# A change to a kernel

A Trainium2 kernel in raw Bass for eight cores. Each change is traced through the code before it is run; then its result is given, and at the end why.

## The inputs

From the reference program:

~~~python
kernel_name = 'mk_seq_preln_d1_jaxref_1024_ce47e1'
~~~

The reference program's inputs, by name, type and shape, before any split over the cores:

~~~text
L0_attn_x: float32 [16, 2048, 1024]
L0_attn_Wq: float32 [1024, 1024]
L0_attn_Wk: float32 [1024, 1024]
L0_attn_Wv: float32 [1024, 1024]
L0_attn_Wf1: float32 [1024, 128]
L0_attn_Wf2: float32 [128, 1024]
L0_attn_Wbeta: float32 [1024, 8]
L0_attn_Wog1: float32 [1024, 128]
L0_attn_Wog2: float32 [128, 1024]
L0_attn_norm_w: float32 [1024]
L0_attn_Wo: float32 [1024, 1024]
L0_ffn_w1: float32 [1024, 4096]
L0_ffn_b1: float32 [4096]
L0_ffn_w2: float32 [4096, 1024]
L0_ffn_b2: float32 [1024]
~~~

## The kernel

This version passes the check below. Parts that the changes do not touch are left out, as marked.

~~~python
import numpy as np
import ml_dtypes
from contextlib import ExitStack
import concourse.bass as bass
import concourse.mybir as mybir
from concourse.bass_utils import run_bass_kernel_spmd
F32 = mybir.dt.float32
BF16 = mybir.dt.bfloat16
AF = mybir.ActivationFunctionType
ALU = mybir.AluOpType
BF = ml_dtypes.bfloat16
AX = mybir.AxisListType.X
BATCH, NCORES, SEQ, D, H, HD = 16, 8, 2048, 1024, 8, 128
C, MACRO, FFN = 64, 256, 4096
SEQ_PER_CORE = BATCH // NCORES
NSUB, MACROS_PER_SEQ = MACRO // 128, SEQ // MACRO
NM = SEQ_PER_CORE * MACROS_PER_SEQ
EPS_LN, EPS_K, EPS_RMS = 1e-5, 1e-6, 1e-6
TOK = 128
NMA = SEQ // TOK
U = 32
WEIGHTS = [("Wq", [D, D]), ("Wk", [D, D]), ("Wv", [D, D]),
# ... lines 23 to 26 left out
def build_program():
    nc = bass.Bass("TRN2", target_bir_lowering=False)
    x_h = nc.dram_tensor("x", [SEQ_PER_CORE, SEQ, D], F32, kind="ExternalInput")
    wh = {nm: nc.dram_tensor(nm, shp, F32, kind="ExternalInput") for nm, shp in WEIGHTS}
    out_h = nc.dram_tensor("out", [SEQ_PER_CORE, SEQ, D], F32, kind="ExternalOutput")
    x2_dram = nc.dram_tensor("x2scratch", [SEQ_PER_CORE, SEQ, D], F32, kind="Internal")
    wbf = {nm: nc.dram_tensor(f"wbf_{nm}", [128, 8 * D], BF16, kind="Internal")
           for nm in ("Wq", "Wk", "Wv", "Wo")}
    for nm, shp in (("w1", [D, FFN]), ("w2", [FFN, D])):
        wbf[nm] = nc.dram_tensor(f"wbf_{nm}", shp, BF16, kind="Internal")
# ... lines 37 to 56 left out
    with ExitStack() as ctx:
        def sb(cx, name, shape, dt=F32):
            return cx.enter_context(nc.sbuf_tensor(name, shape, dt))
        def sem(name):
            return ctx.enter_context(nc.semaphore(name))
        PS = [ctx.enter_context(nc.psum_tensor(f"PB{i}", [128, 512], F32)) for i in range(8)]
        ident = sb(ctx, "ident", [128, 128], BF16)
        IDB = ident[:]
        def psb(i):
            return PS[i][:].bitcast(BF16)
        bank_full = [sem(f"bank_full{i}") for i in range(8)]
        bank_read = [sem(f"bank_read{i}") for i in range(8)]
        RING_D, RING_P, RING_C = (0, 1, 2), (3, 4), (5, 6, 7)
        USE, fills, turns = {}, [0] * 8, {}
        def next_bank(ring, *key):
            turn = turns.get(ring, 0)
            turns[ring] = turn + 1
            b = ring[turn % len(ring)]
            fills[b] += 1
            USE[key] = (b, fills[b])
            return b, fills[b]
# ... lines 78 to 82 left out
        d_wv, d_ffn, d_vh, d_x2 = sem("d_wv"), sem("d_ffn"), sem("d_vh"), sem("d_x2")
        a_ln, a_sq, a_lam, a_e, a_dc, a_rv = (sem(n) for n in (
            "a_ln", "a_sq", "a_lam", "a_e", "a_dc", "a_rv"))
        a_s0b, a_ysq, a_rms = (sem(n) for n in ("a_s0b", "a_ysq", "a_rms"))
        v_set, v_wo, v_ln, v_xn, v_cmp, v_lm, v_el, v_t16 = (sem(n) for n in (
            "v_set", "v_wo", "v_ln", "v_xn", "v_cmp", "v_lm", "v_el", "v_t16"))
        v_tr, v_sp, v_t21, v_x64, v_scan, v_c, v_hl = (sem(n) for n in (
            "v_tr", "v_sp", "v_t21", "v_x64", "v_scan", "v_c", "v_hl"))
        g_set, g_mul, g_dec, g_v, g_gate, g_t, g_z = (sem(n) for n in (
            "g_set", "g_mul", "g_dec", "g_v", "g_gate", "g_t", "g_z"))
        with ExitStack() as ca:
            WA = sb(ca, "WA", [128, 8 * D], BF16)
            WB = sb(ca, "WB", [128, 8 * D], BF16)
# ... lines 96 to 117 left out
            NE = 2
            E = [sb(ca, f"E{i}", [128, 8 * (C + 1)]) for i in range(NE)]
# ... lines 120 to 125 left out
            TT = sb(ca, "TT", [128, U * 128], BF16)
            Tn = sb(ca, "Tn", [128, U * 128], BF16)
            Vh = sb(ca, "Vh", [128, U * 128], BF16)
            gate = sb(ca, "gate", [128, 2048], BF16)
            gtmp = sb(ca, "gtmp", [128, 512])
            S0f = sb(ca, "S0f", [128, 16 * HD])
            S0b = sb(ca, "S0b", [128, 16 * HD], BF16)
# ... lines 133 to 137 left out
            R = sb(ca, "R", [128, 16 * 128], BF16)
            W = sb(ca, "W", [128, 16 * 128], BF16)
            RR = sb(ca, "RR", [128, MACRO], BF16)
            rst = sb(ca, "rst", [8, MACRO])
            cc = sb(ca, "cc", [128, 64])
            ceb = sb(ca, "ceb", [128, 32])
            tosteps = sb(ca, "tosteps", [128, 256])
            dcol = sb(ca, "dcol", [128, 64])
# ... lines 146 to 148 left out
            cmpT = gtmp[:].bitcast(BF16)
            def un(t, w):
                return t.rearrange("p (u w) -> p u w", w=w)
            M3, TT3, Tn3, Kt3, B3 = un(Mb, 128), un(TT[:], 128), un(Tn[:], 128), un(Kt[:], 128), un(Bt[:], 128)
# ... lines 153 to 155 left out
            def two_steps(t, lo, n):
                a = t[:]
                return bass.AP(a.tensor, a.offset + lo, [list(a.ap[0]), [C + 1, 8], [1, n], [1, 2]])
# ... lines 159 to 186 left out
            def pe_gate(e, m):
                ob, on = USE["fo", m]
                e.wait_ge(bank_read[ob], on)
                for hp in range(4):
                    b, n = next_bank(RING_D, "gt", m, hp)
                    if n > 1:
                        e.wait_ge(bank_read[b], n - 1)
                    for h2 in range(2):
                        h = 2 * hp + h2
                        t = e.matmul(PS[b][:, h2 * 256:(h2 + 1) * 256], Wog2[:, h * 128:(h + 1) * 128],
                                     foh[m % 2][:, 256:512], start=True, stop=True)
                    t.then_inc(bank_full[b], 1)
# ... lines 199 to 274 left out
            def pe_steps(e, m):
                b, n = next_bank(RING_D, "cs", m)
                e.wait_ge(bank_read[b], n - 1)
                e.wait_ge(v_c, 3 * (m + 1))
                for c in range(2):
                    t = e.matmul(PS[b][:, c * 16:(c + 1) * 16], tosteps[:, c * 128:(c + 1) * 128],
                                 ceb[:, 16:32], start=True, stop=True)
                t.then_inc(bank_full[b], 1)
            def pe_merge(e, m):
# ... lines 284 to 287 left out
                for nm, hp in order:
# ... lines 289 to 293 left out
                    elif nm == "U1":
                        zb, zn = USE["Z1", m, hp]
                        e.wait_ge(bank_read[zb], zn)
                        if hp == 0 and m:
                            e.wait_ge(g_z, m)
                        lhs, rhs = Tn, R
                    elif nm == "Z2":
                        e.wait_ge(v_x64, 4 * m + hp + 1)
                        lhs, rhs = Mb, X64
                    else:
                        zb, zn = USE["Z2", m, hp]
                        e.wait_ge(bank_read[zb], zn)
                        e.wait_ge(v_t21, 4 * m + hp + 1)
                        lhs, rhs = Tn, R
                    for i in range(8):
                        u = 8 * hp + i
                        t = e.matmul(PS[b][:, i * 64:(i + 1) * 64], lhs[:, u * 128:(u + 1) * 128],
                                     rhs[:, u * 64:(u + 1) * 64], start=True, stop=True)
                    t.then_inc(bank_full[b], 1)
            def pe_chain(e, m):
                if m == 0:
                    e.wait_ge(v_set, 3)
                for c in range(2):
                    for g in range(4):
                        b, n = next_bank(RING_C, "R", m, c, g)
                        if n > 1:
                            e.wait_ge(bank_read[b], n - 1)
                        if m or c:
                            e.wait_ge(a_s0b, 4 * (2 * m + c - 1) + g + 1)
                        for i in range(4):
                            a = 4 * g + i
                            u = 2 * a + c
                            t = e.matmul(PS[b][:, i * 128:(i + 1) * 128], Bt[:, u * 128:(u + 1) * 128],
                                         S0b[:, a * 128:(a + 1) * 128], start=True, stop=True)
                        t.then_inc(bank_full[b], 1)
                    for g in range(4):
                        b, n = next_bank(RING_C, "W", m, c, g)
                        e.wait_ge(bank_read[b], n - 1)
                        rb, rn = USE["R", m, c, g]
                        e.wait_ge(bank_read[rb], rn)
                        ub, un_ = USE["U2", m, g]
                        e.wait_ge(bank_read[ub], un_)
                        for i in range(4):
                            a = 4 * g + i
                            u = 2 * a + c
                            t = e.matmul(PS[b][:, i * 128:(i + 1) * 128], TT[:, u * 128:(u + 1) * 128],
                                         R[:, a * 128:(a + 1) * 128], start=True, stop=True)
                        t.then_inc(bank_full[b], 1)
                    for g in range(4):
                        b, n = next_bank(RING_C, "S", m, c, g)
                        e.wait_ge(bank_read[b], n - 1)
                        wb, wn = USE["W", m, c, g]
                        e.wait_ge(bank_read[wb], wn)
                        kb, kn = USE["Kt", m, g]
                        e.wait_ge(bank_read[kb], kn)
                        for i in range(4):
                            a = 4 * g + i
                            u = 2 * a + c
                            t = e.matmul(PS[b][:, i * 128:(i + 1) * 128], Ktm[:, u * 128:(u + 1) * 128],
                                         W[:, a * 128:(a + 1) * 128], start=True, stop=True)
                        t.then_inc(bank_full[b], 1)
                        if g % 2:
                            half = g // 2
                            b, n = next_bank(RING_C, "O", m, c, half)
                            e.wait_ge(bank_read[b], n - 1)
                            for hp in (2 * half, 2 * half + 1):
                                qb, qn = USE["Aq", m, hp]
                                e.wait_ge(bank_read[qb], qn)
                            for i in range(8):
                                a = 8 * half + i
                                u = 2 * a + c
                                e.matmul(PS[b][:, i * 64:(i + 1) * 64], S0b[:, a * 128:(a + 1) * 128],
                                         qd[:, u * 64:(u + 1) * 64], start=True, stop=False)
                                t = e.matmul(PS[b][:, i * 64:(i + 1) * 64], W[:, a * 128:(a + 1) * 128],
                                             Aq[:, u * 64:(u + 1) * 64], start=False, stop=True)
                            t.then_inc(bank_full[b], 1)
            def pe_lt(e, m):
                e.wait_ge(v_xn, 2 * (m + 1))
                for g in range(2):
                    b, n = next_bank(RING_D, "lt", m, g)
                    if n > 1:
                        e.wait_ge(bank_read[b], n - 1)
                    for i in range(8):
                        kk, s = 4 * g + i // 2, i % 2
                        t = e.transpose(psb(b)[:, i * 128:(i + 1) * 128],
                                        xn[:, s * D + kk * 128:s * D + (kk + 1) * 128], IDB)
                    t.then_inc(bank_full[b], 1)
            def pe_rs(e, m):
                b, n = next_bank(RING_D, "rs", m)
                e.wait_ge(bank_read[b], n - 1)
                for h in range(8):
                    e.wait_ge(a_ysq, 4 * m + h // 2 + 1)
                    t = e.matmul(PS[b][:, 0:MACRO], rowsum[:, 127 - h:255 - h],
                                 R[:, h * MACRO:(h + 1) * MACRO], start=(h == 0), stop=(h == 7))
                t.then_inc(bank_full[b], 1)
# ... lines 389 to 412 left out
            def pe_a(e):
                e.wait_ge(d_const, 16 * 6)
                e.wait_ge(v_set, 2)
                pe_lt(e, 0)
                for it in range(-1, NMA):
# ... lines 418 to 434 left out
            def dve_ln(e, m):
# ... lines 436 to 448 left out
                for s in range(2):
                    e.tensor_scalar(xn[:, s * D:(s + 1) * D], xs[:, s * D:(s + 1) * D],
                                    lncol[:, 24 + 2 * s:25 + 2 * s], lncol[:, 30 + s:31 + s],
                                    ALU.subtract, ALU.mult).then_inc(v_xn, 1)
            def dve_lt(e, m):
                for g in range(2):
                    b, n = USE["lt", m, g]
                    e.wait_ge(bank_full[b], n)
                    e.tensor_copy(lnT[:, g * 1024:(g + 1) * 1024], psb(b)).then_inc(bank_read[b], 1)
            def dve_M(e, m):
# ... lines 459 to 462 left out
                for i in range(8):
# ... lines 464 to 466 left out
                    cb = cc[:, 32 * (m % 2) + u:32 * (m % 2) + u + 4].unsqueeze(2).broadcast_to((128, 4, 128))
                    e.tensor_tensor(M3[:, u:u + 4, :], un(PS[b][:], 128), cb, ALU.mult).then_inc(bank_read[b], 1)
                mb = mask[:].unsqueeze(1).broadcast_to((128, 8, C))
                for hp in range(4):
                    b, n = USE["Aq", m, hp]
                    e.wait_ge(bank_full[b], n)
                    e.tensor_tensor(un(Aq[:, hp * 512:(hp + 1) * 512], C), un(PS[b][:], C), mb,
                                    ALU.mult).then_inc(bank_read[b], 1)
            def dve_lanes(e, m):
                for i in range(8):
# ... lines 477 to 486 left out
                for j in range(31):
# ... lines 488 to 491 left out
                    if j:
                        e.wait_ge(v_el, 62 * m + 2 * j)
                    e.tensor_tensor(t3, tj, lj, ALU.mult).then_inc(v_el, 1)
                    e.wait_ge(v_el, 62 * m + 2 * j + 1)
                    e.tensor_tensor(T3[:, 0:j + 1, j + 1:32], T3[:, 0:j + 1, j + 1:32], t3,
                                    ALU.add).then_inc(v_el, 1)
                e.wait_ge(v_el, 62 * (m + 1))
                e.tensor_copy(T16, Tl[:]).then_inc(v_t16, 1)
# ... lines 500 to 520 left out
            def dve_scan(e, m):
                for hp in range(4):
                    sl = slice(hp * 8 * (C + 1), (hp + 1) * 8 * (C + 1))
                    e.wait_ge(a_lam, 8 * m + 2 * hp + 2)
                    e.tensor_tensor_scan(lam[:, sl], keep[:], lam[:, sl], 0.0, ALU.mult,
                                         ALU.add).then_inc(v_scan, 1)
            def dve_c(e, m):
                b, n = USE["ss", m]
                eb, en = USE["be", m]
                e.wait_ge(bank_read[eb], en)
                e.tensor_scalar(ceb[:, 0:16], ceb[:, 0:16], 1.0, None, ALU.add).then_inc(v_c, 1)
                e.wait_ge(v_c, 3 * m + 1)
                e.wait_ge(bank_full[b], n)
                e.wait_ge(a_rv, 2 * m + 2)
                if m:
                    cb, cn = USE["cs", m - 1]
                    e.wait_ge(bank_full[cb], cn)
                e.scalar_tensor_tensor(ceb[:, 16:32], PS[b][:, 0:16], EPS_K, ceb[:, 0:16],
                                       ALU.add, ALU.mult).then_inc(bank_read[b], 1)
                e.wait_ge(bank_read[b], n)
                e.reciprocal(ceb[:, 16:32], ceb[:, 16:32]).then_inc(v_c, 1)
                e.wait_ge(v_c, 3 * m + 2)
                e.tensor_scalar(ceb[:, 16:32], ceb[:, 16:32], -2.0, None, ALU.mult).then_inc(v_c, 1)
            def dve_steps(e, m):
                b, n = USE["cs", m]
                e.wait_ge(bank_full[b], n)
                e.tensor_copy(cc[:, 32 * (m % 2):32 * (m % 2) + 32].rearrange("p (h s c) -> p c s h", h=8, s=2),
                              PS[b][:, 0:32].rearrange("p (c s h) -> p c s h", c=2, s=2)).then_inc(bank_read[b], 1)
            def dve_merge(e, m):
                for hp in range(4):
                    us = slice(8 * hp, 8 * hp + 8)
                    b, n = USE["U1", m, hp]
                    p3 = un(PS[b][:], 64)
                    e.wait_ge(bank_full[b], n)
                    e.tensor_copy(TT3[0:32, us, 32:64], p3[0:32, :, 0:32])
                    e.tensor_copy(TT3[64:96, us, 96:128], p3[64:96, :, 32:64]).then_inc(bank_read[b], 1)
                    e.wait_ge(bank_read[b], n)
                    if m:
                        zb, zn = USE["Z2", m - 1, hp]
                        e.wait_ge(bank_full[zb], zn)
                    e.tensor_copy(X64_3[64:128, us, :], TT3[64:128, us, 64:128]).then_inc(v_x64, 1)
                    e.transpose(Tn3[32:64, us, 0:32], TT3[0:32, us, 32:64]).then_inc(v_t21, 1)
            def dve_chain(e, m):
                p = 32 * (m % 2)
                for c in range(2):
                    for g in range(4):
                        b, n = USE["R", m, c, g]
                        e.wait_ge(bank_full[b], n)
                        if c == 0:
                            e.wait_ge(d_vh, 64 * (m + 1))
                            zb, zn = USE["U2", m, g]
                            e.wait_ge(bank_full[zb], zn)
                        else:
                            zb, zn = USE["W", m, 0, g]
                            e.wait_ge(bank_full[zb], zn)
                        for i in range(4):
                            a = 4 * g + i
                            u = 2 * a + c
                            h, s = a // 2, a % 2
                            vo = ((2 * s + c) * 8 + h) * 128
                            t = e.scalar_tensor_tensor(R[:, a * 128:(a + 1) * 128],
                                                       PS[b][:, i * 128:(i + 1) * 128],
                                                       cc[:, p + u:p + u + 1], Vh[:, vo:vo + 128],
                                                       ALU.mult, ALU.add)
                        t.then_inc(bank_read[b], 1)
                    for g in range(4):
                        b, n = USE["S", m, c, g]
                        e.wait_ge(bank_full[b], n)
                        e.wait_ge(g_dec, 4 * (2 * m + c) + g + 1)
                        for i in range(4):
                            a = 4 * g + i
                            u = 2 * a + c
                            t = e.scalar_tensor_tensor(S0f[:, a * 128:(a + 1) * 128],
                                                       PS[b][:, i * 128:(i + 1) * 128],
                                                       dcol[:, p + u:p + u + 1],
                                                       S0f[:, a * 128:(a + 1) * 128], ALU.mult, ALU.add)
                        t.then_inc(bank_read[b], 1)
                        if g % 2:
                            half = g // 2
                            b, n = USE["O", m, c, half]
                            e.wait_ge(bank_full[b], n)
                            if c == 0 and half == 0:
                                e.wait_ge(g_gate, 4 * (m + 1))
                                if m:
                                    ob, on = USE["wo", m - 1, 3]
                                    e.wait_ge(bank_full[ob], on)
                                if m + 1 < NMA:
                                    sb_, sn = USE["ss", m + 1]
                                    e.wait_ge(bank_full[sb_], sn)
                            ya = y[:].rearrange("p (a c t) -> p a c t", c=2, t=C)[:, 8 * half:8 * half + 8, c, :]
                            ga = gate[:].rearrange("p (a c t) -> p a c t", c=2, t=C)[:, 8 * half:8 * half + 8, c, :]
                            e.tensor_tensor(ya, un(PS[b][:], C), ga, ALU.mult).then_inc(bank_read[b], 1)
            def dve_hl(e, m):
                e.wait_ge(a_rms, 2 * (m + 1))
                if m:
                    b, n = USE["bc", m - 1, 3]
                    e.wait_ge(bank_full[b], n)
                else:
                    e.wait_ge(g_set, 5)
                e.tensor_copy(RR[0:8, :], rst[:]).then_inc(v_hl, 1)
                e.wait_ge(v_hl, 2 * m + 1)
                e.tensor_tensor(RR[32:40, :], rst[:], RR[0:8, :], ALU.subtract).then_inc(v_hl, 1)
            def dve_out(e, m):
                for hp in range(4):
# ... lines 625 to 627 left out
                    yh = y[:, hp * 512:(hp + 1) * 512]
                    e.tensor_tensor(yh, PS[b][:], yh, ALU.mult).then_inc(bank_read[b], 1)
                e.wait_ge(d_xr, 32 * (m + 1))
                for i in range(4):
                    b, n = USE["wo", m, i]
                    e.wait_ge(bank_full[b], n)
                    xr = Mx[:, i * 512:(i + 1) * 512]
                    e.tensor_tensor(xr, PS[b][:], xr, ALU.add).then_inc(bank_read[b], 1)
            def dve_a(e):
                for i, val in enumerate((EPS_LN, EPS_K, EPS_RMS, 1.0)):
                    t = e.memset(epsc[:, i:i + 1], val)
                t.then_inc(v_set, 1)
                e.memset(onescol[:], 1.0).then_inc(v_set, 1)
                dve_ln(e, 0)
                dve_lt(e, 0)
                e.wait_ge(d_nw, 16)
                for kp in range(4):
                    e.wait_ge(d_stage[kp % 2], 16 * (kp // 2 + 1))
                    for k2 in range(2):
                        kk = 2 * kp + k2
                        t = e.tensor_scalar((Ktm if kk < 4 else Bt)[:, (kk % 4) * D:(kk % 4 + 1) * D],
                                            (S0f if kp % 2 == 0 else Mx)[:, k2 * D:(k2 + 1) * D],
                                            nw[:, kk:kk + 1], None, ALU.mult)
                    t.then_inc(v_wo, 1)
                e.wait_ge(v_wo, 4)
                e.memset(S0f[:], 0.0)
                e.memset(S0b[:], 0.0).then_inc(v_set, 1)
                for it in range(-1, NMA):
                    if it >= 0:
# ... lines 657 to 676 left out
            def act_ln(e, m):
                e.wait_ge(v_ln, 6 * (m + 1))
                e.activation(lncol[:, 28:30], lncol[:, 25:29:2], AF.Ln, bias=epsc[:, 0:1]).then_inc(a_ln, 1)
                e.wait_ge(a_ln, 2 * m + 1)
                if m:
                    e.wait_ge(v_xn, 2 * m)
                e.activation(lncol[:, 30:32], lncol[:, 28:30], AF.Exp, scale=-0.5).then_inc(a_ln, 1)
            def act_Kt(e, m):
                for hp in range(4):
                    b, n = USE["Kt", m, hp]
                    e.wait_ge(bank_full[b], n)
                    if m:
                        sb_, sn = USE["S", m - 1, 1, hp]
                        e.wait_ge(bank_full[sb_], sn)
                    elif hp == 0:
                        e.wait_ge(d_wos, 32)
                    e.copy(Ktm[:, hp * 1024:(hp + 1) * 1024], psb(b)).then_inc(bank_read[b], 1)
            def act_gate(e, m):
                for hp in range(4):
                    b, n = USE["gt", m, hp]
                    e.wait_ge(bank_full[b], n)
                    if m or hp:
                        e.wait_ge(g_gate, 4 * m + hp)
                    if m and hp == 0:
                        e.wait_ge(v_sp, m)
                    e.activation(gtmp[:], PS[b][:], AF.Tanh, scale=0.5).then_inc(bank_read[b], 1)
            def act_dense(e, m):
                for hp in range(4):
# ... lines 705 to 722 left out
                e.wait_ge(bank_full[b], n)
                e.copy(foh[m % 2][:], PS[b][:]).then_inc(bank_read[b], 1)
                for i in range(4):
                    b, n = USE["v", m, i]
                    e.wait_ge(bank_full[b], n)
                    if m and i == 0:
                        e.wait_ge(d_vh, 64 * m)
                    e.activation(v[:, i * 512:(i + 1) * 512], PS[b][:], AF.Silu).then_inc(bank_read[b], 1)
            def act_f(e, m):
                b, n = USE["be", m]
                e.wait_ge(bank_full[b], n)
                if m:
                    e.wait_ge(v_c, 3 * m)
                e.activation(ceb[:, 0:16], PS[b][:, 0:16], AF.Exp, scale=-1.0).then_inc(bank_read[b], 1)
                for hp in range(4):
                    b, n = USE["f2", m, hp]
# ... lines 739 to 741 left out
                    l3 = lam3[:, 8 * hp:8 * hp + 8, 1:C + 1]
                    e.activation(l3, un(PS[b][:], C), AF.Exp, scale=-1.0).then_inc(bank_read[b], 1)
                    e.wait_ge(bank_read[b], n)
                    e.activation(l3, l3, AF.Ln, bias=epsc[:, 3:4]).then_inc(a_lam, 2)
# ... lines 746 to 751 left out
                e.wait_ge(a_rv, 2 * m + 1)
                e.activation(rv[:, p:p + 16], rv[:, p:p + 16], AF.Exp, scale=-0.5).then_inc(a_rv, 1)
            def act_e(e, m, idx):
                hp, n = idx % 4, 8 * m + idx
                e.wait_ge(v_scan, 4 * m + hp + 1)
                if n >= NE:
                    j = n - NE
                    e.wait_ge(g_mul, 12 * (j // 8) + ((j % 8 + 1) if j % 8 < 4 else 6 + 2 * (j % 8 - 4)))
                e.activation(E[n % NE][:], lam[:, hp * 520:(hp + 1) * 520], AF.Exp,
                             scale=1.0 if idx < 4 else -1.0).then_inc(a_e, 1)
            def act_dc(e, m):
                e.wait_ge(v_scan, 4 * (m + 1))
                if m >= 2:
                    b, n = USE["S", m - 2, 1, 3]
                    e.wait_ge(bank_read[b], n)
                e.activation(dcol[:, 32 * (m % 2):32 * (m % 2) + 32].unsqueeze(2), lam3[:, :, C:C + 1], AF.Exp,
                             scale=-1.0).then_inc(a_dc, 1)
            def act_merge(e, m):
                order = (("Z1", 0), ("Z1", 1), ("Z1", 2), ("Z1", 3), ("Z2", 0), ("Z2", 1), ("U2", 0),
                         ("Z2", 2), ("U2", 1), ("Z2", 3), ("U2", 2), ("U2", 3))
                for nm, hp in order:
                    b, n = USE[nm, m, hp]
                    e.wait_ge(bank_full[b], n)
                    if nm == "U2":
                        e.copy(TT3[0:64, 8 * hp:8 * hp + 8, 64:128],
                               un(PS[b][:], 64)[0:64, :, :]).then_inc(bank_read[b], 1)
                    else:
                        if nm == "Z1" and hp == 0 and m:
                            rb, rn = USE["rs", m - 1]
                            e.wait_ge(bank_full[rb], rn)
                        if nm == "Z2":
                            ub, un_ = USE["U1", m, hp]
                            e.wait_ge(bank_full[ub], un_)
                        e.copy(R[:, hp * 512:(hp + 1) * 512], PS[b][:]).then_inc(bank_read[b], 1)
            def act_W(e, m, c, g):
                b, n = USE["W", m, c, g]
                e.wait_ge(bank_full[b], n)
                if m or c:
                    pm, pc = (m, 0) if c else (m - 1, 1)
                    for key in (("S", pm, pc, g), ("O", pm, pc, g // 2)):
                        rb, rn = USE[key]
                        e.wait_ge(bank_full[rb], rn)
                e.copy(W[:, g * 512:(g + 1) * 512], PS[b][:]).then_inc(bank_read[b], 1)
            def act_S(e, m, c, g):
                b, n = USE["S", m, c, g]
                e.wait_ge(bank_read[b], n)
                ob, on = USE["O", m, c, g // 2]
                e.wait_ge(bank_full[ob], on)
                e.copy(S0b[:, g * 512:(g + 1) * 512], S0f[:, g * 512:(g + 1) * 512]).then_inc(a_s0b, 1)
            def act_chain(e, m):
                nxt = m + 1 < NMA
                for c in range(2):
                    for g in range(4):
                        act_W(e, m, c, g)
                    if nxt:
                        act_e(e, m + 1, 2 + 2 * c)
                    for g in range(4):
                        act_S(e, m, c, g)
                    if nxt:
                        act_e(e, m + 1, 3 + 2 * c)
            def act_rms(e, m):
                for hp in range(4):
                    for key in (("O", m, 1, hp // 2), ("O", m, 0, hp // 2)):
                        b, n = USE[key]
                        e.wait_ge(bank_read[b], n)
                    wb, wn = USE["W", m, 1, 3]
                    e.wait_ge(bank_full[wb], wn)
                    e.activation(R[:, hp * 512:(hp + 1) * 512], y[:, hp * 512:(hp + 1) * 512],
                                 AF.Square).then_inc(a_ysq, 1)
                b, n = USE["rs", m]
                e.wait_ge(bank_full[b], n)
                if m:
                    e.wait_ge(v_hl, 2 * m)
                e.activation(rst[:], PS[b][0:8, 0:MACRO], AF.Ln, scale=1.0 / HD,
                             bias=epsc[0:8, 2:3]).then_inc(bank_read[b], 1)
                e.wait_ge(bank_read[b], n)
                e.activation(rst[:], rst[:], AF.Exp, scale=-0.5).then_inc(a_rms, 2)
            def act_a(e):
                e.wait_ge(v_set, 1)
                act_ln(e, 0)
                for it in range(-1, NMA):
                    nxt = it + 1 < NMA
                    if it >= 0:
                        act_Kt(e, it)
                        act_gate(e, it)
                    if nxt:
                        act_dense(e, it + 1)
                        act_f(e, it + 1)
                    if it >= 0:
                        act_merge(e, it)
                    if nxt:
                        act_dc(e, it + 1)
                        act_e(e, it + 1, 0)
                        act_e(e, it + 1, 1)
                    if it >= 0:
                        act_chain(e, it)
                    elif nxt:
                        for idx in range(2, 6):
                            act_e(e, it + 1, idx)
                    if it + 2 < NMA:
                        act_ln(e, it + 2)
                    if it >= 0:
                        act_rms(e, it)
                    if nxt:
                        act_e(e, it + 1, 6)
                        act_e(e, it + 1, 7)
            def pool_mul(e, m, idx):
                hp, n = idx % 4, 8 * m + idx
                ks = k[:, hp * 512:(hp + 1) * 512].rearrange("p (u t) -> p u t", t=C)
                k2 = ks.unsqueeze(3).broadcast_to((128, 8, C, 2))
                us = slice(hp * 1024, (hp + 1) * 1024)
                e.wait_ge(a_e, n + 1)
                if idx < 4:
                    b, w = USE["k", m, hp]
                    e.wait_ge(bank_read[b], w)
                    if m:
                        b, w = USE["Aq", m - 1, hp]
                        e.wait_ge(bank_full[b], w)
                    dst, cnt = Kt, 1
                else:
                    if m:
                        b, w = USE["R", m - 1, 1, hp]
                        e.wait_ge(bank_full[b], w)
                    elif idx == 4:
                        e.wait_ge(d_wos, 32)
                    dst = Bt
                d4 = dst[:, us].rearrange("p (u t s) -> p u t s", t=C, s=2)
                e.tensor_tensor(d4, k2, two_steps(E[n % NE], 0, C), ALU.mult).then_inc(g_mul, 1)
                if idx >= 4:
                    b, w = USE["q", m, hp]
                    e.wait_ge(bank_read[b], w)
                    if m:
                        b, w = USE["O", m - 1, 1, hp // 2]
                        e.wait_ge(bank_full[b], w)
                    e.tensor_tensor(un(qd[:, hp * 512:(hp + 1) * 512], C), un(q[:, hp * 512:(hp + 1) * 512], C),
                                    un(E[n % NE][:], C + 1)[:, :, 1:C + 1], ALU.mult).then_inc(g_mul, 1)
            def pool_dec(e, m, c):
                p = 32 * (m % 2)
                e.wait_ge(a_dc, m + 1)
                if m == 0 and c == 0:
                    e.wait_ge(v_set, 3)
                for g in range(4):
                    if m or c:
                        pm, pc = (m, 0) if c else (m - 1, 1)
                        e.wait_ge(a_s0b, 4 * (2 * pm + pc) + g + 1)
                    d4 = dcol[:, p + 8 * g + c:p + 8 * g + 8:2].unsqueeze(2).broadcast_to((128, 4, 128))
                    s3 = S3[:, 4 * g:4 * g + 4, :]
                    e.tensor_tensor(s3, s3, d4, ALU.mult).then_inc(g_dec, 1)
            def pool_v(e, m):
                p = 16 * (m % 2)
                e.wait_ge(a_rv, 2 * m + 2)
                for s in range(2):
                    for j in range(2):
                        b, n = USE["v", m, 2 * s + j]
                        e.wait_ge(bank_read[b], n)
                    v3 = un(v[:, s * D:(s + 1) * D], 128)
                    e.tensor_tensor(v3, v3, rv[:, p + 8 * s:p + 8 * s + 8].unsqueeze(2).broadcast_to((128, 8, 128)),
                                    ALU.mult).then_inc(g_v, 1)
            def pool_gate(e, m):
                for hp in range(4):
                    b, n = USE["gt", m, hp]
                    e.wait_ge(bank_read[b], n)
                    if m:
                        ob, on = USE["O", m - 1, 1, hp // 2]
                        e.wait_ge(bank_read[ob], on)
                    e.tensor_scalar(gate[:, hp * 512:(hp + 1) * 512], gtmp[:], 0.5, 0.5, ALU.mult,
                                    ALU.add).then_inc(g_gate, 1)
            def pool_lane_init(e, m):
                if m:
                    e.wait_ge(v_t16, m)
                e.memset(Tl[:], 0.0).then_inc(g_t, 1)
                e.wait_ge(g_t, 2 * m + 1)
                e.memset(Tl[:, 0:1024:33], 1.0).then_inc(g_t, 1)
            def pool_clear(e, m):
                if m:
                    b, n = USE["U2", m - 1, 3]
                    e.wait_ge(bank_full[b], n)
                    e.wait_ge(g_gate, 4 * (m + 1))
                    e.memset(Tn3[32:64, :, 0:32], 0.0).then_inc(g_z, 1)
                    e.wait_ge(g_z, m)
            def pool_a(e):
                for dst, nm in ((WA, "Wq"), (WB, "Wk")):
                    e.dma_start(dst[:].rearrange("p (k j) -> p k j", k=8),
                                wh[nm].ap().rearrange("(k p) j -> p k j", p=128)
                                ).then_inc(d_wq0 if nm == "Wq" else d_wk0, 16)
                for dst, nm, w in ((Wf1, "Wf1", HD), (Wog1, "Wog1", HD), (Wbe, "Wbeta", H)):
                    e.dma_start(dst[:].rearrange("p (k j) -> p k j", k=8),
                                wh[nm].ap().rearrange("(k p) j -> p k j", p=128)).then_inc(d_small, 16)
                for dst, nm in ((Wf2, "Wf2"), (Wog2, "Wog2")):
                    e.dma_start(dst[:], wh[nm].ap()).then_inc(d_small, 16)
                e.dma_start(wbf["Wv"].ap().rearrange("p (k j) -> p k j", k=8),
                            wh["Wv"].ap().rearrange("(k p) j -> p k j", p=128)).then_inc(d_wv, 16)
                e.memset(lam3[:, :, 0:1], 0.0).then_inc(g_set, 1)
                for t in (TT, Tn, X32, X64):
                    z = e.memset(t[:], 0.0)
                e.memset(RR[:], 0.0)
                e.memset(Vh[:], 0.0).then_inc(g_set, 4)
                for i, nm in enumerate(("w1", "w2")):
                    if i:
                        e.wait_ge(d_ffn, 16)
                    e.dma_start(wbf[nm].ap(), wh[nm].ap()).then_inc(d_ffn, 16)
                pool_lane_init(e, 0)
                for it in range(-1, NMA):
                    nxt = it + 1 < NMA
                    if it >= 0:
                        pool_gate(e, it)
                        pool_clear(e, it)
                    if nxt:
                        pool_v(e, it + 1)
                    if it >= 0:
                        pool_dec(e, it, 0)
                    if nxt:
                        pool_mul(e, it + 1, 0)
                        pool_mul(e, it + 1, 1)
                    if it >= 0:
                        pool_dec(e, it, 1)
                    if nxt:
                        for idx in range(2, 8):
                            pool_mul(e, it + 1, idx)
                    if it >= 0 and nxt:
                        pool_lane_init(e, it + 1)
            def tok_rows(h, m, s):
                return h.ap()[s, m * TOK:(m + 1) * TOK, :]
            def sp_x(e, m):
                if m:
                    e.wait_ge(v_xn, 2 * m)
                e.dma_start(xs[:].rearrange("p (s d) -> p s d", s=2),
                            x_h.ap()[:, m * TOK:(m + 1) * TOK, :].rearrange("s t d -> t s d")).then_inc(d_x, 16)
            def sp_wv(e, m):
                b, n = USE["q", m, 3]
                e.wait_ge(bank_full[b], n)
                if m == 0:
                    e.wait_ge(d_wqs, 16)
                    e.wait_ge(d_wv, 16)
                e.dma_start(WA[:], wbf["Wv"].ap()).then_inc(d_wa, 16)
            def sp_vh(e, m):
                e.wait_ge(g_v, 2 * (m + 1))
                if m:
                    b, n = USE["R", m - 1, 1, 3]
                    e.wait_ge(bank_read[b], n)
                else:
                    e.wait_ge(g_set, 5)
                for s in range(2):
                    for c in range(2):
                        e.dma_start(Vh[1::2, (2 * s + c) * 1024:(2 * s + c + 1) * 1024],
                                    v[c * C:(c + 1) * C, s * D:(s + 1) * D]).then_inc(d_vh, 16)
            def sync_a(e):
                sp_x(e, 0)
                for dst, src in ((ident, c_ident), (mask, c_mask), (rowsum, c_rowsum),
                                 (rowpick, c_rowpick), (keep, c_keep), (tosteps, c_tosteps)):
                    e.dma_start(dst[:], src.ap()).then_inc(d_const, 16)
                e.dma_start(nw[:], wh["norm_w"].ap().rearrange("(k p) -> p k", p=128),
                            allow_slow_non_contiguous=True).then_inc(d_nw, 16)
                for kp in range(4):
                    if kp >= 2:
                        e.wait_ge(v_wo, kp - 1)
                    e.dma_start((S0f if kp % 2 == 0 else Mx)[:].rearrange("p (k j) -> p k j", k=2),
                                wh["Wo"].ap()[kp * 256:(kp + 1) * 256, :].rearrange("(k p) j -> p k j", p=128)
                                ).then_inc(d_stage[kp % 2], 16)
                sp_x(e, 1)
                e.wait_ge(d_wq0, 16)
                e.dma_start(wbf["Wq"].ap(), WA[:]).then_inc(d_wqs, 16)
                e.wait_ge(v_wo, 4)
                e.dma_start(wbf["Wo"].ap()[:, 0:4 * D], Ktm[:]).then_inc(d_wos, 16)
# ... lines 1016 to 1019 left out
                for it in range(-1, NMA):
                    nxt = it + 1 < NMA
                    if nxt:
                        if it >= 0:
                            sp_wv(e, it + 1)
                    if it >= 0 and nxt:
                        b, n = USE["k", it + 1, 3]
                        e.wait_ge(bank_full[b], n)
# ... lines 1028 to 1035 left out
                    if it >= 0:
# ... lines 1037 to 1039 left out
                        for s in range(2):
                            e.dma_start(Mx[:, s * D:(s + 1) * D], tok_rows(x_h, it, s)).then_inc(d_xr, 16)
                    if nxt:
                        sp_vh(e, it + 1)
                    if it >= 0 and it + 3 < NMA:
# ... lines 1045 to 1062 left out
        with ExitStack() as cb:
# ... lines 1064 to 1084 left out
            RB = 0
            def act_ln(e, m, base, x_sb, yT, xsem, xval, ycnt):
                for sub in range(NSUB):
# ... lines 1088 to 1096 left out
                    e.wait_ge(a_lnb, 3 * r + 2)
                    e.activation(lncol[:, 7:8], lncol[:, 6:7], AF.Exp, scale=-0.5).then_inc(a_lnb, 1)
            def dve_ln(e, base, x_sb, yT, xsem, xval, rows=NSUB):
                for sub in range(rows):
# ... lines 1101 to 1110 left out
                    e.tensor_tensor(lncol[:, 4:5], lncol[:, 1:2], lncol[:, 1:2],
                                    ALU.mult).then_inc(v_lnb, 1)
                    e.wait_ge(v_lnb, 6 * r + 4)
                    e.tensor_tensor(lncol[:, 5:6], lncol[:, 3:4], lncol[:, 4:5],
                                    ALU.subtract).then_inc(v_lnb, 1)
                    e.wait_ge(a_lnb, 3 * r + 3)
                    e.tensor_scalar(yT[:, sub * D:(sub + 1) * D], xs, lncol[:, 1:2],
                                    lncol[:, 7:8], ALU.subtract, ALU.mult).then_inc(v_lnb, 1)
            def sp_xb(e, m):
                if m >= NM:
                    return
                s, t0 = m % SEQ_PER_CORE, (m // SEQ_PER_CORE) * MACRO
                if m >= 2:
                    e.wait_ge(u_y, 8 * (m - 1))
                    e.wait_ge(v_lnb, 6 * (RB + 2 * (m - 1)))
                for sub in range(NSUB):
                    e.dma_start(xP[m % 2][:, sub * D:(sub + 1) * D],
                                x2_dram.ap()[s, t0 + sub * 128:t0 + (sub + 1) * 128, :]
                                ).then_inc(e_x[m % 2], 16)
# ... lines 1130 to 1175 left out
            def dve_ltb(e, m):
                for grp in range(2):
                    e.wait_ge(q_lt, 2 * m + grp + 1)
                    for i in range(8):
                        kk, sub = grp * 4 + i % 4, i // 4
                        t = e.tensor_copy(lnTP[m % 2][:, kk * MACRO + sub * 128:
                                                      kk * MACRO + (sub + 1) * 128],
                                          psb(7)[:, i * 128:(i + 1) * 128])
                    t.then_inc(u_lt, 1)
            def dve_b(e):
# ... lines 1186 to 1194 left out
                for m in range(NM):
# ... lines 1196 to 1198 left out
                    for sub in range(NSUB):
                        for j in range(2):
# ... lines 1201 to 1207 left out
                            e.tensor_tensor(y_sb[:, c0:c0 + 512], PS[4 + 2 * sub + j][:],
                                            b2bc[:, j * 512:(j + 1) * 512], ALU.add).then_inc(u_y, 1)
                            e.wait_ge(u_y, 2 * i + 1)
                            e.tensor_tensor(y_sb[:, c0:c0 + 512], y_sb[:, c0:c0 + 512],
                                            xP[m % 2][:, c0:c0 + 512], ALU.add).then_inc(u_y, 1)
                    if m + 1 < NM:
                        dve_ltb(e, m + 1)
# ... lines 1215 to 1227 left out
            def pe_b(e):
# ... lines 1229 to 1233 left out
                for j in range(2):
                    e.matmul(PS[1 + j][:], onesrow[:], wstage[0:1, j * 512:(j + 1) * 512],
                             start=True, stop=True).then_inc(q_b, 1)
                pe_ltb(e, 0)
                e.wait_ge(u_b, 3)
# ... lines 1239 to 1276 left out
def _in_maps(x, weights):
    maps = []
    for c in range(NCORES):
        m = {"x": np.ascontiguousarray(x[c * SEQ_PER_CORE:(c + 1) * SEQ_PER_CORE])}
        m.update(weights)
        maps.append(m)
    return maps
# ... lines 1284 to 1302 left out
~~~

## The check

Each version is built for the chip and then run in the instruction-level simulator with its race detector on. The run must end, and the outputs must be finite and agree with the reference within bounds. A version can fail by a data race, a semaphore race, a deadlock, NaN or inf, wrong values, a read of memory that it has not written, or a refusal by the build. The simulator fills memory that was never written with NaN and refuses most reads of bytes that still belong to an earlier tile.

## Change 1, to the kernel above

~~~diff
--- before.py
+++ after.py
@@ -326,6 +326,8 @@
                             t = e.matmul(PS[b][:, i * 128:(i + 1) * 128], Bt[:, u * 128:(u + 1) * 128],
                                          S0b[:, a * 128:(a + 1) * 128], start=True, stop=True)
                         t.then_inc(bank_full[b], 1)
+                    if c == 0:
+                        e.wait_ge(d_vh, 64 * (m + 1))
                     for g in range(4):
                         b, n = next_bank(RING_C, "W", m, c, g)
                         e.wait_ge(bank_read[b], n - 1)
@@ -336,8 +338,11 @@
                         for i in range(4):
                             a = 4 * g + i
                             u = 2 * a + c
+                            vo = ((2 * (a % 2) + c) * 8 + a // 2) * 128
+                            e.matmul(PS[b][:, i * 128:(i + 1) * 128], TT[:, u * 128:(u + 1) * 128],
+                                     Vh[:, vo:vo + 128], start=True, stop=False)
                             t = e.matmul(PS[b][:, i * 128:(i + 1) * 128], TT[:, u * 128:(u + 1) * 128],
-                                         R[:, a * 128:(a + 1) * 128], start=True, stop=True)
+                                         R[:, a * 128:(a + 1) * 128], start=False, stop=True)
                         t.then_inc(bank_full[b], 1)
                     for g in range(4):
                         b, n = next_bank(RING_C, "S", m, c, g)
@@ -567,34 +572,21 @@
                         b, n = USE["R", m, c, g]
                         e.wait_ge(bank_full[b], n)
                         if c == 0:
-                            e.wait_ge(d_vh, 64 * (m + 1))
                             zb, zn = USE["U2", m, g]
                             e.wait_ge(bank_full[zb], zn)
                         else:
                             zb, zn = USE["W", m, 0, g]
                             e.wait_ge(bank_full[zb], zn)
-                        for i in range(4):
-                            a = 4 * g + i
-                            u = 2 * a + c
-                            h, s = a // 2, a % 2
-                            vo = ((2 * s + c) * 8 + h) * 128
-                            t = e.scalar_tensor_tensor(R[:, a * 128:(a + 1) * 128],
-                                                       PS[b][:, i * 128:(i + 1) * 128],
-                                                       cc[:, p + u:p + u + 1], Vh[:, vo:vo + 128],
-                                                       ALU.mult, ALU.add)
-                        t.then_inc(bank_read[b], 1)
+                        cb = cc[:, p + 8 * g + c:p + 8 * g + 8:2].unsqueeze(2).broadcast_to((128, 4, 128))
+                        e.tensor_tensor(un(R[:, g * 512:(g + 1) * 512], 128), un(PS[b][:], 128), cb,
+                                        ALU.mult).then_inc(bank_read[b], 1)
                     for g in range(4):
                         b, n = USE["S", m, c, g]
                         e.wait_ge(bank_full[b], n)
-                        e.wait_ge(g_dec, 4 * (2 * m + c) + g + 1)
-                        for i in range(4):
-                            a = 4 * g + i
-                            u = 2 * a + c
-                            t = e.scalar_tensor_tensor(S0f[:, a * 128:(a + 1) * 128],
-                                                       PS[b][:, i * 128:(i + 1) * 128],
-                                                       dcol[:, p + u:p + u + 1],
-                                                       S0f[:, a * 128:(a + 1) * 128], ALU.mult, ALU.add)
-                        t.then_inc(bank_read[b], 1)
+                        if m or c:
+                            e.wait_ge(g_dec, 4 * (2 * m + c - 1) + g + 1)
+                        ss = S0f[:, g * 512:(g + 1) * 512]
+                        e.tensor_tensor(ss, PS[b][:], ss, ALU.add).then_inc(bank_read[b], 1)
                         if g % 2:
                             half = g // 2
                             b, n = USE["O", m, c, half]
@@ -797,7 +789,14 @@
                 e.wait_ge(bank_read[b], n)
                 ob, on = USE["O", m, c, g // 2]
                 e.wait_ge(bank_full[ob], on)
-                e.copy(S0b[:, g * 512:(g + 1) * 512], S0f[:, g * 512:(g + 1) * 512]).then_inc(a_s0b, 1)
+                if c == 0 and g == 0:
+                    e.wait_ge(a_dc, m + 1)
+                for i in range(4):
+                    a = 4 * g + i
+                    d = 32 * (m % 2) + 2 * a + c
+                    t = e.activation(S0b[:, a * 128:(a + 1) * 128], S0f[:, a * 128:(a + 1) * 128],
+                                     AF.Copy, scale=dcol[:, d:d + 1])
+                t.then_inc(a_s0b, 1)
             def act_chain(e, m):
                 nxt = m + 1 < NMA
                 for c in range(2):
@@ -888,12 +887,8 @@
             def pool_dec(e, m, c):
                 p = 32 * (m % 2)
                 e.wait_ge(a_dc, m + 1)
-                if m == 0 and c == 0:
-                    e.wait_ge(v_set, 3)
                 for g in range(4):
-                    if m or c:
-                        pm, pc = (m, 0) if c else (m - 1, 1)
-                        e.wait_ge(a_s0b, 4 * (2 * pm + pc) + g + 1)
+                    e.wait_ge(a_s0b, 4 * (2 * m + c) + g + 1)
                     d4 = dcol[:, p + 8 * g + c:p + 8 * g + 8:2].unsqueeze(2).broadcast_to((128, 4, 128))
                     s3 = S3[:, 4 * g:4 * g + 4, :]
                     e.tensor_tensor(s3, s3, d4, ALU.mult).then_inc(g_dec, 1)
@@ -958,15 +953,18 @@
                         pool_clear(e, it)
                     if nxt:
                         pool_v(e, it + 1)
-                    if it >= 0:
-                        pool_dec(e, it, 0)
                     if nxt:
                         pool_mul(e, it + 1, 0)
                         pool_mul(e, it + 1, 1)
                     if it >= 0:
+                        pool_dec(e, it, 0)
+                    if nxt:
+                        for idx in range(2, 6):
+                            pool_mul(e, it + 1, idx)
+                    if it >= 0 and nxt:
                         pool_dec(e, it, 1)
                     if nxt:
-                        for idx in range(2, 8):
+                        for idx in range(6, 8):
                             pool_mul(e, it + 1, idx)
                     if it >= 0 and nxt:
                         pool_lane_init(e, it + 1)
@@ -987,8 +985,8 @@
             def sp_vh(e, m):
                 e.wait_ge(g_v, 2 * (m + 1))
                 if m:
-                    b, n = USE["R", m - 1, 1, 3]
-                    e.wait_ge(bank_read[b], n)
+                    b, n = USE["W", m - 1, 1, 3]
+                    e.wait_ge(bank_full[b], n)
                 else:
                     e.wait_ge(g_set, 5)
                 for s in range(2):
~~~

### Trace

1. Hunks in order.
   - pe_chain gains a PE wait on `d_vh` for c == 0, before the W group loop.
   - Each W column block becomes two matmuls into one PSUM region: TT×Vh with start, then TT×R with stop.
   - dve_chain loses its `d_vh` wait. R becomes one broadcast multiply by `cc`, and S becomes a plain add into S0f whose `g_dec` wait is one half-step earlier.
   - act_S becomes four ACT Copy activations scaled by `dcol`, with a wait on `a_dc`.
   - pool_dec drops `v_set` and waits on the same step's `a_s0b`.
   - pool_a moves dec(it,0) after mul 0 and 1 and dec(it,1) after mul 5, and skips the last dec(·,1).
   - sp_vh waits on W's `bank_full` instead of R's `bank_read`.

2. Algebra of W. Before, R = cc·PS + Vh and W = TTᵀR. Now W = TTᵀVh + TTᵀ(cc·PS). For g=1, i=2, c=1: a=6, u=13, and the new `vo = ((2*0+1)*8+3)*128` equals the old one with h=3, s=0. The values agree apart from rounding.

3. PSUM accumulation. Is a block's partial sum lost when the next block uses start=True in the same bank? The Trainium skill (PSUM page) says a `first_mm` matmul clears the written-bits of the whole bank on its quadrants, and not the data. Block i issues its start and then its accumulate before block i+1 starts, and the PE's matmuls complete in program order. Block i needs no further addition when its bits go. The columns are disjoint and 128 wide. The sums survive.

4. Operands of the new matmul. Vh and TT are both BF16 with 128 partitions, and the output is 128 fp32 columns. Even partitions of Vh come from `e.memset(Vh[:], 0.0).then_inc(g_set, 4)`; odd ones come from sp_vh, which for m=0 waits `g_set, 5` first. PE then waits `d_vh, 64 * (m + 1)`. Four DMAs of 16 per m make 64, 128, ..., 1024 at m=15, so the full count is required each time. For c=1 the earlier PE wait covers both halves. TT is covered by the U2 `bank_read` wait, which stands before the i loop.

5. Vh overwrite. sp_vh(m) now waits `USE["W", m - 1, 1, 3]` on `bank_full`, the last PE read of Vh for m-1. DVE no longer reads Vh, so this is the right reader. The v buffer keeps its own `d_vh` wait in act_dense.

6. Could that wait close a cycle? W(m-1,1,3) takes the bank that W(m-1,1,0) used three fills earlier in RING_C, so it needs act_W(m-1,1,0). That sits after act_S(m-1,0,·) and act_e(m,3). act_e(m,3) needs `g_mul` 12m+2, which is mul 1 of m, and that needs act_e(m,1) and k(m). SP itself has already waited on k(m,3) before sp_vh(m), and f(m) precedes ACT's merge. No printed dependency goes back to a DMA that SP issues after sp_vh(m). On PE, the new wait follows R 0..3 of c=0; the old DVE wait at R g=0 would have held R g=3's bank anyway. There is no cycle in the printed lines; parts of sync_a and pe_a are left out.

7. DVE R. `cc[:, p + 8*g + c : p + 8*g + 8 : 2]` gives 8g+c, +2, +4, +6, four columns matching u = 2(4g+i)+c. At g=3, p=32, c=1 it ends at 63 of 64 columns. One PSUM input and one SBUF input is the form dve_M uses. `cc` comes from dve_steps, which increments the cs bank's `bank_read`. Does the lost `d_vh` wait leave this read unordered? PE waits on RING_D `bank_read` before reusing those banks and DVE later waits on `bank_full` of M, Aq and U1 fills, so completion of the copy is carried back. R's overwrite is guarded by U2 for c=0 and by W(m,0,g) for c=1, both kept.

8. State algebra. Old: S0f·d, then d·PS + that. New: S0f + PS, S0b = d·(S0f+PS), and Pool multiplies S0f by d afterwards. They are equal. m=0, c=0 adds to zeros: the DVE memset precedes the S0b memset that raises `v_set`, PE waits `v_set, 3` before R, and DVE's S wait on `bank_full` carries that back, although the direct Pool wait went away.

9. Counts on S0f. Pool dec(m,c) waits `a_s0b` 4(2m+c)+g+1, raised by act_S(m,c,g) after its fourth activation. DVE S(m,c,g) waits `g_dec` 4(2m+c-1)+g+1. For m=0, c=1, g=0 that is 1, from dec(0,0). For m=1, c=0, g=0 it is 5, from dec(0,1). For m=15, c=1, g=3 it is 124; the decs produced are 15·8+4 = 124. The order DVE add, ACT read, Pool decay, next add is fully fenced. S0b's overwrite still waits on O `bank_full`.

10. act_S operands. Scale is `dcol[:, d:d + 1]`, a [128,1] fp32 pointer; the ScalarE page allows pointer scales. d = 32(m%2)+2a+c matches u. The same-engine read after act_dc is closed by `e.wait_ge(a_dc, m + 1)` at the first group. Only the fourth activation increments, and ACT is a strict FIFO.

11. dcol overwrite. act_dc(m) writes the half that Pool dec(m-2,1) reads, while its printed wait on S(m-2,1,3) `bank_read` now fires before that dec. Is there a race? ACT reaches act_dc(m) in it=m-1, after act_gate(m-1), whose hp=1 trip waits `g_gate` 4(m-1)+1. That comes from pool_gate(m-1,0), behind dec(m-2,1) in Pool's stream. The GPSIMD page warns that Pool instructions do not synchronise cores, but each core finishes its share of N before N+1, and completion needs all eight cores. So the gate's completion implies the dec's. For m=2: pool_gate(1,0) follows dec(0,1). Closed.

12. Pool reorder. dec(it,0) stands behind mul 0 and 1 of it+1, which need act_e 0 and 1, issued before act_chain. act_e 2 and 3 need mul 0 and 1. act_S(it,0) then feeds dec(it,0), which feeds DVE S(it,1). act_e 4 needs mul 2, act_e 5 needs mul 3; both follow dec(it,0). Mul 4 needs act_e 4, R(it,1,0) and O(it,1,0), which need only dec(it,0). Mul 5 needs act_e 5, after act_S(it,1,3). Then dec(it,1) runs; mul 6 needs act_e 6, after act_rms. Every edge points backwards. At it=-1 the muls run 0..7 as before. No deadlock shows.

13. Weighing. An unseen line counting `g_dec` to 128 would hang, but none is printed. The riskiest access is Pool's late `dcol` read against act_dc, closed by `e.wait_ge(g_gate, 4 * m + hp)`. The new Vh read on PE is closed by `d_vh`. No fault was found; the forecast is a pass.

Verdict before the run: it passes the check (chance of passing: 88 in 100).

### Result

The version passed the check. It also gave the right result on a Trainium2 chip.

## Why change 1 passed

A near version failed with a data race:

~~~text
RaceCondition: Single-core race (core 0)
WRITE(Vh) without proper synchronization with prior op READ(Vh) which is PE instruction #813, but this WRITE is only synchronized with PE instructions through #812. The current op is SDMA packets on HWDGE queue of SP (qSPDynamicHW) engines 0,1,2,3,4,5,6,7,8,9,10,11,12,13,14,15 (#30 on engine 0).
Prior Instruction I-1020 :  PE Matmult out=[dt.float32@PB7_set:[[512, 128], [1, 128]]] in=[dt.bfloat16@Vh_set+1024:[[4096, 128], [1, 128]], dt.bfloat16@TT_set+128:[[4096, 128], [1, 128]]] start_tensor_calc=True stop_tensor_calc=False tile_size=(128, 128) tile_position=(0, 0) 
[cut]
~~~

From that version to this one:

~~~diff
--- before.py
+++ after.py
@@ -986,6 +986,6 @@
                 e.wait_ge(g_v, 2 * (m + 1))
                 if m:
-                    b, n = USE["R", m - 1, 1, 3]
-                    e.wait_ge(bank_read[b], n)
+                    b, n = USE["W", m - 1, 1, 3]
+                    e.wait_ge(bank_full[b], n)
                 else:
                     e.wait_ge(g_set, 5)
~~~

Change 1 moves the last reader of `Vh`. Before it, DVE read `Vh` in the `scalar_tensor_tensor` whose last trip raised `bank_read` of R, so `USE["R", m - 1, 1, 3]` on `bank_read` covered every read. Now PE reads `Vh` in the W group, and those matmuls follow the R products. The old semaphore would say only that DVE had consumed R.

The near version kept that wait. Its message names the PE matmul reading `Vh_set+1024` and `TT_set+128`. With the new `vo`, 1024 means c=1, a=0, and u=1 gives 128: the first `Vh` product of W(·,1,0). The SP write was ordered with PE only through #812, while the read is #813. That fits R's `bank_read`, which reaches back only to the R matmuls.

The passing version waits on `bank_full` of W(m-1,1,3). `t.then_inc(bank_full[b], 1)` sits on that group's last matmul, and the TensorE page says matmuls complete in program order, so all earlier `Vh` reads are finished. In the other direction, `e.wait_ge(d_vh, 64 * (m + 1))` on PE asks for the full four DMAs of 16, replacing the wait removed from DVE. The rule comes from the code and the message: the release must follow the new reader.

The trace in hindsight. The forecast was right. Step 5 decided it, with step 4 for the opposite direction. Step 12 is false in "R(it,1,0) and O(it,1,0), which need only dec(it,0)": they need the `a_s0b` counts of act_S(it,0,·) and the act_W copies. DVE asks for dec(it,0) only at S(it,1,·), by `4 * (2 * m + c - 1) + g + 1`. The no-cycle finding survives. Step 7's ordering of `cc` through M, Aq and U1 rested on left-out ring choices, and steps 6 and 12 on partly left-out queues. The pass settles those doubts for the simulator, and the separate chip run gave the right result.

To carry over. When a buffer's last read moves from one engine to a later instruction on another, check that the wait before its next overwrite counts the new reader's completion, and that the new reader carries the wait for the data's arrival.
